# A change to a kernel

A Trainium2 kernel in Tile for eight cores. Each change is traced through the code before it is run; then its result is given, and at the end why.

## The inputs

From the reference program:

~~~python
kernel_name = 'mk_decoder_preln_d1_seqx_r8_e9571b'
~~~

The reference program's inputs, by name, type and shape, before any split over the cores:

~~~text
x: bfloat16 [16, 64, 128]
ctx_768: bfloat16 [16, 64, 96]
L0_attn_Wq: bfloat16 [128, 128]
L0_attn_bq: bfloat16 [128]
L0_attn_Wk: bfloat16 [128, 128]
L0_attn_bk: bfloat16 [128]
L0_attn_Wv: bfloat16 [128, 128]
L0_attn_bv: bfloat16 [128]
L0_attn_Wo: bfloat16 [128, 128]
L0_attn_bo: bfloat16 [128]
L0_xattn_Wq: bfloat16 [128, 512]
L0_xattn_Wk: bfloat16 [96, 512]
L0_xattn_Wv: bfloat16 [96, 512]
L0_xattn_Wo: bfloat16 [512, 128]
L0_xattn_bo: bfloat16 [128]
L0_ffn_gate_w: bfloat16 [128, 8]
L0_ffn_exp_gate: bfloat16 [8, 128, 176]
L0_ffn_exp_up: bfloat16 [8, 128, 176]
L0_ffn_exp_down: bfloat16 [8, 176, 128]
L0_ffn_sh_gate: bfloat16 [2, 128, 176]
L0_ffn_sh_up: bfloat16 [2, 128, 176]
L0_ffn_sh_down: bfloat16 [2, 176, 128]
~~~

## The kernel

This version passes the check below.

~~~python
import numpy as np
import ml_dtypes
from concourse import mybir
import concourse.bass as bass
AF = mybir.ActivationFunctionType
ALU = mybir.AluOpType
AX = mybir.AxisListType
BF = mybir.dt.bfloat16
F32 = mybir.dt.float32
F16 = mybir.dt.float16
I32 = mybir.dt.int32
ALLC = ("core_a", "core_b", "hbm")
def input_shard_spec():
    return {"x": (ALLC, None, None), "ctx_768": (ALLC, None, None)}
def _consts():
    p = np.arange(128)
    ident = np.eye(128, dtype=np.float32)
    dim = p % 8
    inv = 1.0 / 10000.0 ** (2.0 * (dim // 2) / 8.0)
    pos = (p % 64)[None, :]
    ang = inv[:, None] * pos
    cos = np.cos(ang)
    sin = np.sin(ang) * np.where(dim % 2 == 0, -1.0, 1.0)[:, None]
    mask = np.zeros((128, 4, 128), np.float32)
    for j in range(4):
        mask[(p // 8) % 4 == j, j, :] = 1.0
    ones32 = np.zeros((128, 2, 32), np.float32)
    for hp in range(2):
        for i2 in range(2):
            c0 = 16 * i2 + 8 * hp
            ones32[64 * hp:64 * hp + 64, i2, c0:c0 + 8] = 1.0
    bones = np.zeros((128, 128), np.float32)
    bones[:64, :64] = 1.0
    bones[64:, 64:] = 1.0
    ones2 = np.zeros((128, 2), np.float32)
    ones2[:64, 0] = 1.0
    ones2[64:, 1] = 1.0
    bf = ml_dtypes.bfloat16
    cstb = np.concatenate([bones, ones32.reshape(128, 64), mask.reshape(128, 512), ones2], axis=1).astype(bf)
    trig = np.concatenate([cos, sin], axis=1).astype(np.float32)
    return cstb, trig, ident
def kernel(tc, ins, outs):
    nc = tc.nc
    out = outs[0]
    V, S, G, T, Y = nc.vector, nc.scalar, nc.gpsimd, nc.tensor, nc.sync
    cstb_np, trig_np, idf_np = _consts()
    cstb_d = nc.inline_tensor(cstb_np, name="kcstb")
    idf_d = nc.inline_tensor(idf_np, name="kidf")
    trig_d = nc.inline_tensor(trig_np, name="ktrig")
    def after(later, earlier):
        tc.add_manual_dep(later.ins, earlier.ins.name,
                          mybir.DependencyInfo(mybir.DependencyClass.NoSync, mybir.DependencyReason.DATA),
                          reason="order")
    with tc.sbuf_pool(name="sb", bufs=1) as sb, tc.psum_pool(name="ps", bufs=1) as ps:
        def st(shape, dt=BF, name=None, tag=None):
            return sb.tile(list(shape), dt, name=name, tag=tag or name)
        def bank(k, shape, name, n=1):
            return ps.tile(list(shape), F32, name=name, offset=2048 * k)
        x = st([128, 128], BF, "x")
        cstb = st([128, 706], BF, "cstb")
        idf = st([128, 128], F32, "idf")
        trig = st([128, 2, 128], F32, "trig")
        wqk = st([128, 2, 128], BF, "wqk")
        wvo = st([128, 2, 128], BF, "wvo")
        bcol = st([128, 5], BF, "bcol")
        ctx = st([128, 96], BF, "ctx")
        xwq = st([128, 512], BF, "xwq")
        xwk = st([96, 512], BF, "xwk")
        xwv = st([96, 512], BF, "xwv")
        xwo = st([128, 4, 128], BF, "xwo")
        gw = st([128, 8], BF, "gw")
        wg = st([128, 8, 176], BF, "wg")
        wgB = st([128, 8, 64], BF, "wgB")
        wuB = st([128, 8, 64], BF, "wuB")
        wu = st([128, 8, 176], BF, "wu")
        sg = st([128, 384], BF, "sg")
        su = st([128, 384], BF, "su")
        wdA = st([128, 8, 128], BF, "wdA")
        wdB = st([128, 8, 128], BF, "wdB")
        sdn = st([128, 3, 128], BF, "sdn")
        def col(k, src):
            return dict(out=bcol[:, k:k + 1], in_=ins[src][:].unsqueeze(1), allow_slow_non_contiguous=True)
        S.preload_act_table_set("natural_log_exp_and_others")
        Y.dma_start(out=x[:], in_=ins["x"][:].flatten_outer_dims())
        S.dma_start(out=wqk[:, 0, :], in_=ins["L0_attn_Wq"][:])
        Y.dma_start(out=wqk[:, 1, :], in_=ins["L0_attn_Wk"][:])
        S.dma_start(**col(0, "L0_attn_bq"))
        Y.dma_start(**col(1, "L0_attn_bk"))
        Y.dma_start(out=trig[:].rearrange("p a f -> p (a f)"), in_=trig_d[:])
        Y.dma_start(out=cstb[:], in_=cstb_d[:])
        Y.dma_start(out=wvo[:, 0, :], in_=ins["L0_attn_Wv"][:])
        Y.dma_start(out=wvo[:, 1, :], in_=ins["L0_attn_Wo"][:])
        Y.dma_start(out=ctx[:], in_=ins["ctx_768"][:].flatten_outer_dims())
        Y.dma_start(out=xwk[:], in_=ins["L0_xattn_Wk"][:])
        Y.dma_start(out=xwv[:], in_=ins["L0_xattn_Wv"][:])
        Y.dma_start(out=xwq[:], in_=ins["L0_xattn_Wq"][:])
        Y.dma_start(out=xwo[:], in_=ins["L0_xattn_Wo"][:].rearrange("(c p) e -> p c e", p=128))
        V32 = st([128, 2, 8, 32], F16, "V32")
        Kbd = st([128, 4, 2, 2, 64], F16, "Kbd")
        Vbd = st([128, 2, 4, 2, 64], F16, "Vbd")
        onef = st([128, 128], F32, "onef")
        isw_t = st([128, 2, 128], BF, "isw")
        cen = st([128, 128], BF, "cen")
        half = st([128, 128], BF, "half")
        avg = st([128, 128], BF, "avg")
        epst = st([128, 1], F32, "epst")
        shift = st([128, 256], BF, "shift")
        m8b = st([128, 8], F32, "m8b")
        ident = isw_t[:, 0, :]
        swap = isw_t[:, 1, :]
        isw = isw_t[:].rearrange("p a f -> p (a f)")
        G.memset(onef[:], 1.0)
        id_i = G.affine_select(out=ident, in_=onef[:], pattern=[[-1, 128]], base=0, channel_multiplier=1,
                        compare_op=ALU.is_equal, fill=0.0)
        wz = st([128, 512], BF, "wz")
        V.memset(avg[:], 1.0 / 128.0)
        V.memset(wz[:], 0.0)
        V.memset(epst[:], 1e-5)
        eh = float(np.float32(1e-5).astype(ml_dtypes.bfloat16))
        el = float(np.float32(1e-5 - eh).astype(ml_dtypes.bfloat16))
        erow = st([1, 3, 128], BF, "erow")
        V.memset(erow[:, 0, :], eh)
        V.memset(erow[:, 1, :], el)
        V.memset(erow[:, 2, :], 1.0)
        V.memset(shift[:], -56.5)
        V.memset(Kbd[:], 0.0)
        id2 = ident.rearrange("p (a b) -> p a b", b=2)
        sw2 = swap.rearrange("p (a b) -> p a b", b=2)
        V.tensor_copy(sw2[:, :, 0], id2[:, :, 1])
        sw_i = V.tensor_copy(sw2[:, :, 1], id2[:, :, 0])
        for k, src in ((2, "L0_attn_bv"), (3, "L0_attn_bo"), (4, "L0_xattn_bo")):
            after(G.dma_start(**col(k, src)), id_i)
        after(G.dma_start(out=gw[:], in_=ins["L0_ffn_gate_w"][:]), id_i)
        after(G.dma_start(out=idf[:], in_=idf_d[:]), id_i)
        after(G.memset(V32[:], 0.0), id_i)
        G.tensor_scalar_add(cen[:], ident, -1.0 / 128.0)
        after(G.memset(Vbd[:], 0.0), id_i)
        G.tensor_scalar_mul(half[:], ident, 0.5)
        for t, v in ((m8b[:], 3.0e38), (wgB[:, :, 48:64], 0.0), (wuB[:, :, 48:64], 0.0), (sg[:, 352:384], 0.0), (su[:, 352:384], 0.0),
                     (wdB[:], 0.0)):
            after(G.memset(t, v), id_i)
        Y.dma_start(out=wg[:], in_=ins["L0_ffn_exp_gate"][:].rearrange("e d f -> d e f"))
        Y.dma_start(out=wu[:], in_=ins["L0_ffn_exp_up"][:].rearrange("e d f -> d e f"))
        Y.dma_start(out=sg[:, 0:352].rearrange("p (e f) -> p e f", e=2), in_=ins["L0_ffn_sh_gate"][:].rearrange("e d f -> d e f"))
        Y.dma_start(out=su[:, 0:352].rearrange("p (e f) -> p e f", e=2), in_=ins["L0_ffn_sh_up"][:].rearrange("e d f -> d e f"))
        ed = ins["L0_ffn_exp_down"]
        Y.dma_start(out=wdA[:], in_=ed[:, 0:128, :].rearrange("e f d -> f e d"))
        Y.dma_start(out=wdB[0:48, 0::2, :], in_=ed[0::2, 128:176, :].rearrange("e f d -> f e d"))
        Y.dma_start(out=wdB[64:112, 1::2, :], in_=ed[1::2, 128:176, :].rearrange("e f d -> f e d"))
        sdf = ins["L0_ffn_sh_down"][:].rearrange("e f d -> (e f) d")
        Y.dma_start(out=sdn[:, 0:2, :], in_=sdf[0:256, :].rearrange("(c f) d -> f c d", f=128))
        Y.dma_start(out=sdn[0:96, 2, :], in_=sdf[256:352, :])
        G.tensor_copy(wgB[:, :, 0:48], wg[:, :, 128:176])
        G.tensor_copy(wuB[:, :, 0:48], wu[:, :, 128:176])
        bones = cstb[:, 0:128]
        ones32 = cstb[:, 128:192].rearrange("p (i c) -> p i c", i=2)
        mask = cstb[:, 192:704].rearrange("p (j s) -> p j s", j=4)
        ones2 = cstb[:, 704:706]
        def bbc(k, n):
            return bcol[:, k:k + 1].to_broadcast([128, n])
        def warm(n, cols, bk, prev):
            d = bank(bk, [128, 512], f"warm{bk}")
            for _ in range(n):
                m = T.matmul(d[:, 0:cols], lhsT=avg[:], rhs=wz[:, 0:cols], start=True, stop=True)
                if prev is not None:
                    after(m, prev)
                prev = m
            return prev
        s6 = st([128, 6], F32, "s6")
        mv = st([128, 2], F32, "mv")
        ln1 = st([128, 1], F32, "ln1")
        r1 = st([128, 1], F32, "r1")
        xn = st([128, 128], F16, "xn")
        xnT = st([128, 128], F16, "xnT")
        after(V.bn_stats(s6[:], x[:]), sw_i)
        V.bn_aggr(mv[:], s6[:])
        S.activation(ln1[:], mv[:, 1:2], AF.Ln, bias=epst[:])
        S.activation(r1[:], ln1[:], AF.Exp, scale=-0.5)
        V.tensor_scalar(xn[:], x[:], mv[:, 0:1], r1[:], ALU.subtract, ALU.mult)
        pw = bank(0, [128, 4, 128], "pw")
        w_i = warm(5, 448, 6, None)
        after(T.matmul(pw[:, 0:2, :], lhsT=wqk[:, 0, :], rhs=isw, start=True, stop=True), w_i)
        pw_i = T.matmul(pw[:, 2:4, :], lhsT=wqk[:, 1, :], rhs=isw, start=True, stop=True)
        wT = st([128, 4, 128], BF, "wT")
        S.copy(wT[:], pw[:])
        pt = bank(2, [128, 128], "pt")
        pt_i = T.matmul(pt[:], lhsT=xn[:], rhs=ident, start=True, stop=True)
        after(pt_i, warm(1, 448, 6, pw_i))
        S.copy(xnT[:], pt[:])
        pqk = [bank(3, [128, 2, 128], "pqk"), bank(0, [128, 2, 128], "pqr")]
        bqk = bcol[:, 0:2].unsqueeze(2).to_broadcast([128, 2, 128])
        after(T.matmul(pqk[0][:], lhsT=ident, rhs=bqk, start=True, stop=False, skip_group_check=True), pt_i)
        qk_i = T.matmul(pqk[1][:], lhsT=swap, rhs=bqk, start=True, stop=False, skip_group_check=True)
        for r in range(2):
            for k in range(2):
                m = T.matmul(pqk[r][:, k, :], lhsT=wT[:, 2 * k + r, :], rhs=xnT[:], start=False, stop=True,
                             skip_group_check=True)
                after(m, qk_i)
                qk_i = m
        t1 = st([128, 2, 128], F16, "t1")
        t2 = st([128, 2, 128], F16, "t2")
        qkr = st([128, 2, 128], F16, "qkr")
        V.tensor_mul(t1[:], pqk[0][:], trig[:, 0:1, :].to_broadcast([128, 2, 128]))
        V.tensor_mul(t2[:], pqk[1][:], trig[:, 1:2, :].to_broadcast([128, 2, 128]))
        V.tensor_add(qkr[:], t1[:], t2[:])
        qe = st([128, 4, 128], F16, "qe")
        qe_i = V.tensor_mul(qe[:], qkr[:, 0:1, :].to_broadcast([128, 4, 128]), mask)
        pvo = bank(1, [128, 4, 128], "pvo")
        sc_first = []
        w_i = qk_i
        for gg in range(2):
            sc = bank(4 + 2 * gg, [128, 2, 512], f"sc{gg}")
            sc_first.append(sc)
            for g2 in range(2):
                m = T.matmul(sc[:, g2, 0:256], lhsT=avg[:], rhs=shift[:], start=True, stop=False,
                             skip_group_check=True)
                after(m, w_i)
                w_i = m
        after(T.matmul(pvo[:, 0, :], lhsT=wvo[:, 0, :], rhs=ident, start=True, stop=True), w_i)
        T.matmul(pvo[:, 1, :], lhsT=wvo[:, 1, :], rhs=ident, start=True, stop=True)
        T.matmul(pvo[:, 2, :], lhsT=wvo[:, 1, :], rhs=cen[:], start=True, stop=True)
        T.matmul(pvo[:, 3, :], lhsT=x[:], rhs=ident, start=True, stop=True)
        wvoT = st([128, 2, 128], BF, "wvoT")
        woc = st([128, 128], F16, "woc")
        xT = st([128, 128], BF, "xT")
        S.copy(wvoT[:], pvo[:, 0:2, :])
        S.copy(woc[:], pvo[:, 2, :])
        S.copy(xT[:], pvo[:, 3, :])
        pv = bank(2, [128, 2, 128], "pv")
        for hp in range(2):
            for b in range(2):
                T.matmul(pv[64 * hp:64 * hp + 64, b, :], lhsT=bbc(2, 64), rhs=ident,
                         start=(b == 0), stop=False, skip_group_check=True)
        for b in range(2):
            for hp in range(2):
                pv_i = T.matmul(pv[64 * hp:64 * hp + 64, b, :], lhsT=xnT[:, 64 * b:64 * b + 64], rhs=wvoT[:, 0, :],
                                start=False, stop=True, skip_group_check=True)
        pv5 = pv[:].rearrange("p b (g i h d) -> p b g i h d", g=4, i=2, h=2)
        for hp in range(2):
            for i2 in range(2):
                c0 = 16 * i2 + 8 * hp
                dst, src = V32[64 * hp:64 * hp + 64, :, i2::2, c0:c0 + 8], pv5[64 * hp:64 * hp + 64, :, :, i2, hp, :]
                v32_i = V.tensor_copy(dst, src)
                after(v32_i, qe_i)
        pctx = bank(0, [96, 128], "pctx")
        T.matmul(pctx[:], lhsT=ctx[:], rhs=ident, start=True, stop=True)
        ctxT = st([96, 128], BF, "ctxT")
        S.copy(ctxT[:], pctx[:])
        kv_i = []
        pk = bank(0, [128, 4, 2, 64], "pk")
        for c in range(4):
            kv_i.append(T.matmul(pk[:, c], lhsT=xwk[:, 128 * c:128 * c + 128], rhs=ctxT[:], start=True, stop=True))
        for hp in range(2):
            after(V.tensor_copy(Kbd[64 * hp:64 * hp + 64, :, :, hp, :], pk[64 * hp:64 * hp + 64]), v32_i)
        pxv = bank(3, [128, 2, 4, 64], "pxv")
        xwv4 = xwv[:].rearrange("p (c h d) -> p c h d", c=4, h=2)
        for b in range(2):
            for hp in range(2):
                kv_i.append(T.matmul(pxv[64 * hp:64 * hp + 64, b], lhsT=ctxT[:, 64 * b:64 * b + 64],
                                     rhs=xwv4[:, :, hp, :], start=True, stop=True))
        xws = st([128, 4], F32, "xws")
        xwoc = st([128, 4, 128], F16, "xwoc")
        yout = st([128, 128], BF, "yout")
        ysafe = st([128, 128], BF, "ysafe")
        onec = st([128, 1], BF, "onec")
        G.memset(onec[:], 1.0)
        flag = st([1, 1], I32, "flag")
        def submax(sc, k, X):
            sbt = st([128, 128], F32, "smx" + X)
            V.tensor_copy(sbt[:], sc)
            ptr = bank(k, [128, 128], "ptr")
            T.transpose(ptr[:], sbt[:], idf[:])
            mx = st([128, 2], F32, "mx" + X)
            V.reduce_max(mx[:], ptr[:].rearrange("p (h t) -> p h t", h=2), AX.X)
            nm = st([128, 2, 64], BF, "nm" + X)
            V.tensor_scalar_mul(nm[:], mx[:].unsqueeze(2).to_broadcast([128, 2, 64]), -1.0)
            T.matmul(sc, lhsT=nm[:].rearrange("p h t -> p (h t)"), rhs=ident, start=False, stop=True,
                     skip_group_check=True)
        def tail(safe):
            X = "s" if safe else ""
            if safe:
                S.preload_act_table_set("natural_log_exp_and_others")
            P = st([128, 4, 2, 2, 64], BF, "P" + X)
            for gg in range(2):
                sc = bank(4 + 2 * gg, [128, 2, 512], f"sc{gg}s") if safe else sc_first[gg]
                for g2 in range(2):
                    g = 2 * gg + g2
                    o4 = sc[:, g2, 0:256].rearrange("p (i b s) -> p i b s", i=2, b=2)
                    for hp in range(2):
                        for b in range(2):
                            sc_i = T.matmul(o4[64 * hp:64 * hp + 64, :, b, :],
                                     lhsT=qkr[32 * g:32 * g + 32, 1, 64 * b:64 * b + 64],
                                     rhs=qe[32 * g:32 * g + 32, hp::2, 64 * b:64 * b + 64],
                                     start=(safe and b == 0), stop=True, skip_group_check=True)
                            if not safe:
                                after(sc_i, pv_i)
                    if safe:
                        for k in range(2):
                            submax(sc[:, g2, 128 * k:128 * k + 128], 2, X)
                S.activation(P[:, 2 * gg:2 * gg + 2].rearrange("p g i b s -> p g (i b s)"),
                             sc[:, :, 0:256], AF.Exp, scale=8.0 ** -0.5)
            if not safe:
                for k_i in kv_i:
                    after(k_i, sc_i)
            oz = bank(4, [128, 128], "oz")
            oo = bank(2, [128, 128], "oo")
            for gg in range(2):
                for g in (2 * gg, 2 * gg + 1):
                    for i2 in range(2):
                        oz_i = T.matmul(oz[32 * g:32 * g + 32, :], lhsT=ones32[:, i2, :], rhs=P[:, g, i2],
                                 start=(i2 == 0), stop=(i2 == 1), skip_group_check=True, tile_position=(0, 32 * g))
                for g in (2 * gg, 2 * gg + 1):
                    for b in range(2):
                        for i2 in range(2):
                            after(T.matmul(oo[32 * g:32 * g + 32, 64 * b:64 * b + 64], lhsT=V32[:, b, 2 * g + i2, :],
                                           rhs=P[:, g, i2, b, :], start=(b == 0 and i2 == 0), stop=(i2 == 1),
                                           skip_group_check=True, tile_position=(0, 32 * g)), oz_i)
            rz = st([128, 128], F32, "rz" + X)
            S.activation(oz[:], oz[:], AF.Ln)
            S.activation(rz[:], oz[:], AF.Exp, scale=-1.0)
            oT = st([128, 128], F16, "oT" + X)
            oT_i = V.tensor_mul(oT[:], oo[:], rz[:])
            pc = bank(1, [128, 128], "pc")
            def add_pc(first, w, r, stop=False):
                return T.matmul(pc[:], lhsT=w, rhs=r, start=first, stop=stop, skip_group_check=True)
            nT_i = [None]
            norm_i = [None]
            norm_v = [None]
            pvars = {}
            def eps_init(sfx, bk, prev):
                pvars[sfx] = bank(bk, [128, 128], "pvar" + sfx)
                for k in range(2):
                    prev2 = T.matmul(pvars[sfx][:], lhsT=erow[:, 2, :], rhs=erow[:, k, :], start=(k == 0), stop=False,
                                     skip_group_check=True)
                    after(prev2, prev)
                return prev2
            def norm(sfx, wb, prev):
                sq = st([128, 128], BF, "sq" + sfx)
                S.activation(sq[:], pc[:], AF.Square)
                pvar = pvars[sfx]
                v_i = T.matmul(pvar[:], lhsT=avg[:], rhs=sq[:], start=False, stop=True, skip_group_check=True)
                norm_v[0] = v_i
                after(v_i, prev)
                if not safe:
                    if sfx[0] == "2":
                        after(v_i, warm(1, 448, wb, prev))
                    norm_i[0] = warm(3, 480, wb, v_i)
                r = st([128, 128], F32, "r" + sfx)
                S.activation(pvar[:], pvar[:], AF.Ln)
                e = S.activation(r[:], pvar[:], AF.Exp, scale=-0.5)
                nT = st([128, 128], F16, "nT" + sfx)
                nT_i[0] = V.tensor_mul(nT[:], pc[:], r[:])
                return nT, e
            add_pc(True, cen[:], xT[:])
            add_pc(False, cen[:], bbc(3, 128))
            pc_i = add_pc(False, woc[:], oT[:], True)
            if not safe:
                for hp in range(2):
                    vb_i = V.tensor_copy(Vbd[64 * hp:64 * hp + 64, :, :, hp, :], pxv[64 * hp:64 * hp + 64])
                    after(vb_i, oT_i)
                zs = bank(0, [128, 24], "zs")
                for b in range(2):
                    for i in range(8):
                        zs_i = T.matmul(zs[64 * b:64 * b + 64, 2 * i:2 * i + 2], lhsT=P[:, i // 2, i % 2, b, :],
                                        rhs=ones2, start=(i == 0), stop=True, skip_group_check=True)
                after(pc_i, warm(1, 384, 7, eps_init("2", 6, zs_i)))
            else:
                eps_init("2s", 6, pc_i)
            xq_i = [None, None]
            n2T, _ = norm("2" + X, 7, pc_i)
            xq = st([128, 4, 128], F16, "xq" + X)
            for c in range(4):
                pq = bank((3, 7, 6, 2)[c], [128, 128], f"pq{c}")
                pq_i = T.matmul(pq[:], lhsT=xwq[:, 128 * c:128 * c + 128], rhs=n2T[:], start=True, stop=True)
                if not safe and c == 0:
                    after(pq_i, norm_i[0])
                if c % 2 == 0:
                    S.copy(xq[:, c, :], pq[:])
                else:
                    xq_i[1] = V.tensor_copy(xq[:, c, :], pq[:])
            w_i = None if safe else warm(2, 288, 5, pq_i)
            xs = [bank(4 + k, [128, 256], f"xs{k}") for k in range(2)]
            xz = [bank(6 + k, [128, 256], f"xz{k}") for k in range(2)]
            xPs = [st([128, 2, 2, 64], BF, f"xP{k}" + X) for k in range(2)]
            for cc in range(2):
                for c2 in range(2):
                    for b in range(2):
                        xs_i = T.matmul(xs[cc][:, 128 * c2 + 64 * b:128 * c2 + 64 * b + 64],
                                        lhsT=Kbd[:, 2 * cc + c2, b].rearrange("p h t -> p (h t)"),
                                        rhs=xq[:, 2 * cc + c2, 64 * b:64 * b + 64], start=(c2 == 0 and b == 0), stop=True,
                                        skip_group_check=True)
                        if not safe:
                            after(xs_i, w_i)
                if safe:
                    for k in range(2):
                        submax(xs[cc][:, 128 * k:128 * k + 128], 2, X)
                S.activation(xPs[cc][:].rearrange("p c b s -> p (c b s)"), xs[cc][:], AF.Exp, scale=0.125)
            xoT = [st([128, 2, 128], F16, f"xoT{k}" + X) for k in range(2)]
            w_i = None if safe else warm(2, 288, 2, xs_i)
            for cc in range(2):
                xz_i = T.matmul(xz[cc][:], lhsT=bones, rhs=xPs[cc][:], start=True, stop=True)
                if not safe:
                    after(xz_i, w_i)
            xrz = [st([128, 256], F32, f"xrz{k}" + X) for k in range(2)]
            for cc in range(2):
                S.activation(xz[cc][:], xz[cc][:], AF.Ln)
            for cc in range(2):
                xP = xPs[cc]
                xo = bank(2 if cc == 0 else 3, [128, 2, 2, 64], f"xo{cc}")
                for c2 in range(2):
                    for b in range(2):
                        xo_i = T.matmul(xo[:, c2, b, :], lhsT=Vbd[:, b, 2 * cc + c2].rearrange("p h d -> p (h d)"),
                                        rhs=xP[:, c2, b, :], start=True, stop=True)
                        after(xo_i, xz_i)
                S.activation(xrz[cc][:], xz[cc][:], AF.Exp, scale=-1.0)
                xm_i = V.tensor_mul(xoT[cc][:].rearrange("p c s -> p (c s)"), xo[:].rearrange("p c b s -> p (c b s)"),
                                    xrz[cc][:])
            if not safe:
                for c in range(4):
                    for b in range(2):
                        k = 16 + 2 * c
                        after(T.matmul(zs[64 * b:64 * b + 64, k:k + 2], lhsT=xPs[c // 2][:, c % 2, b, :], rhs=ones2,
                                       start=False, stop=True, skip_group_check=True), xo_i)
            if not safe:
                after(V.reduce_sum(xws[:], xwo[:], AX.X), xq_i[1])
                V.scalar_tensor_tensor(xwoc[:], xws[:].unsqueeze(2).to_broadcast([128, 4, 128]), -1.0 / 128.0,
                                       xwo[:], ALU.mult, ALU.add)
            eps_init("3" + X, 4, xo_i)
            add_pc(False, cen[:], bbc(4, 128))
            for c in range(4):
                pc_i = add_pc(False, xwoc[:, c, :], xoT[c // 2][:, c % 2, :], c == 3)
            ysum = bank(5, [128, 128], "ysum")
            T.matmul(ysum[:], lhsT=ident, rhs=x[:], start=True, stop=False)
            T.matmul(ysum[:], lhsT=bbc(3, 128), rhs=ident, start=False, stop=False)
            T.matmul(ysum[:], lhsT=bbc(4, 128), rhs=ident, start=False, stop=False)
            T.matmul(ysum[:], lhsT=oT[:], rhs=wvoT[:, 1, :], start=False, stop=False)
            for c in range(4):
                ys_i = T.matmul(ysum[:], lhsT=xoT[c // 2][:, c % 2, :], rhs=xwo[:, c, :], start=False, stop=False)
                after(ys_i, pc_i)
            if not safe:
                zlo = st([128, 24], F32, "zlo")
                zok = st([128, 24], BF, "zok")
                after(V.tensor_single_scalar(zlo[:], zs[:], 1.0e-18, ALU.is_ge), xm_i)
                V.scalar_tensor_tensor(zok[:], zs[:], 1.0e18, zlo[:], ALU.is_le, ALU.mult)
            n3T, e3 = norm("3" + X, 7, ys_i)
            if not safe:
                zc = bank(0, [1, 24], "zc")
                after(T.matmul(zc[:], lhsT=onec[:], rhs=zok[:], start=True, stop=True), norm_v[0])
                zm = st([1, 1], F32, "zm")
                V.tensor_reduce(zm[:], zc[:], AX.X, ALU.add)
                V.tensor_copy(flag[:], zm[:])
            tl = S.preload_act_table_set("silu_and_others")
            after(tl, e3)
            pl = bank(4, [128, 8], "pl")
            pl_i = T.matmul(pl[:], lhsT=n3T[:], rhs=gw[:], start=True, stop=True)
            if not safe:
                after(pl_i, norm_i[0])
            lg = st([128, 8], F32, "lg" + X)
            lg2 = st([128, 8], F32, "lg2" + X)
            m8 = st([128, 8], F32, "m8" + X)
            nb = st([128, 1], F32, "nb" + X)
            sel = st([128, 8], F32, "sel" + X)
            th = st([128, 8], F32, "th" + X)
            lgc = st([128, 8], F32, "lgc" + X)
            w = st([128, 8], F32, "w" + X)
            V.tensor_copy(lg[:], pl[:])
            V.max(m8[:], lg[:])
            nb_i = V.tensor_scalar(nb[:], m8[:, 0:1], m8[:, 1:2], -0.5, ALU.add, ALU.mult)
            G.tensor_copy(m8b[:, 0:2], m8[:, 0:2])
            G.tensor_scalar_add(lgc[:], lg[:], nb[:])
            def quad(t, e):
                return t[:, e:e + 2, :].rearrange("p e f -> p (e f)")
            chunks = [([wg[:, e, 0:128], wg[:, e + 1, 0:128], quad(wgB, e)],
                       [wu[:, e, 0:128], wu[:, e + 1, 0:128], quad(wuB, e)]) for e in range(0, 8, 2)]
            chunks.append(([sg[:, 128 * k:128 * k + 128] for k in range(3)],
                           [su[:, 128 * k:128 * k + 128] for k in range(3)]))
            pg = [None] * 5
            pu = [None] * 5
            ob = [None] * 8
            obq = [None] * 4
            sl = [st([128, 3, 128], BF, f"sl{q}" + X) for q in range(5)]
            hh = [st([128, 3, 128], BF, f"hh{q}" + X) for q in range(5)]
            swq = [st([128, 2, 128], BF, f"swq{q}" + X) for q in range(4)]
            swt = [swq[e // 2][:, e % 2, :] for e in range(8)]
            last = {"pe": pl_i, "act": tl, "dve": nb_i}
            def seq(eng, i):
                if last[eng] is not None:
                    after(i, last[eng])
                last[eng] = i
                return i
            def gate(q):
                pg[q] = bank((2, 3, 6)[q % 3], [128, 3, 128], f"pg{q}")
                for k in range(3):
                    seq("pe", T.matmul(pg[q][:, k, :], lhsT=chunks[q][0][k], rhs=n3T[:], start=True, stop=True))
                if q == 2:
                    seq("act", S.activation(th[:], lgc[:], AF.Tanh))
                seq("act", S.activation(sl[q][:], pg[q][:], AF.Silu))
            def up(q):
                pu[q] = bank((7, 0, 1)[q % 3], [128, 3, 128], f"pu{q}")
                for k in range(3):
                    seq("pe", T.matmul(pu[q][:, k, :], lhsT=chunks[q][1][k], rhs=n3T[:], start=True, stop=True))
                if q == 0:
                    u0 = st([128, 3, 128], BF, "u0" + X)
                    seq("dve", V.tensor_copy(u0[:], pu[0][:]))
                    seq("dve", V.match_replace(lg2[:], m8b[:], lg[:], -3.0e38))
                    seq("dve", V.tensor_mul(hh[0][:], u0[:], sl[0][:]))
                    seq("dve", V.tensor_tensor(sel[:], lg[:], lg2[:], ALU.not_equal))
                else:
                    seq("dve", V.tensor_mul(hh[q][:], pu[q][:], sl[q][:]))
                if q == 2:
                    seq("dve", V.scalar_tensor_tensor(w[:], th[:], 1.0, sel[:], ALU.add, ALU.mult))
            def down(q):
                o = bank((4, 6, 2, 3)[q], [128, 2, 128], f"ob{q}")
                for k in range(2):
                    e = 2 * q + k
                    ob[e] = o[:, k, :]
                    obq[q] = o
                    seq("pe", T.matmul(ob[e], lhsT=hh[q][:, k, :], rhs=wdA[:, e, :], start=True, stop=False,
                                       skip_group_check=True))
                    seq("pe", T.matmul(ob[e], lhsT=hh[q][:, 2, :], rhs=wdB[:, e, :], start=False, stop=True,
                                       skip_group_check=True))
            def scaled(e, eng):
                we = w[:, e:e + 1]
                if eng == "one":
                    seq("dve", V.tensor_scalar_mul(swt[e], ob[e], we))
                elif eng == "act":
                    seq("act", S.activation(swt[e], ob[e], AF.Copy, scale=we))
                else:
                    seq("dve", V.tensor_mul(swq[e // 2][:], obq[e // 2][:],
                                            w[:, e:e + 2].unsqueeze(2).to_broadcast([128, 2, 128])))
            def total(e, stop=False):
                seq("pe", T.matmul(ysum[:], lhsT=half[:], rhs=swt[e], start=False, stop=stop))
            for q in range(3):
                gate(q)
                up(q)
            gate(3)
            gate(4)
            up(3)
            down(0)
            up(4)
            down(1)
            scaled(0, "act")
            scaled(1, "act")
            down(2)
            scaled(2, "act")
            scaled(3, "act")
            down(3)
            total(0)
            total(1)
            scaled(4, "act")
            scaled(5, "one")
            scaled(6, "dve")
            for k in range(3):
                m = 96 if k == 2 else 128
                seq("pe", T.matmul(ysum[:], lhsT=hh[4][0:m, k, :], rhs=sdn[0:m, k, :], start=False, stop=False))
            total(2)
            total(3)
            total(4)
            total(5)
            total(6)
            total(7, True)
            if safe:
                S.copy(ysafe[:], ysum[:])
                G.tensor_copy(yout[:], ysafe[:])
            else:
                S.copy(yout[:], ysum[:])
        tail(False)
        rv = nc.values_load(flag[0:1, 0:1])
        with tc.If(rv < 3072):
            tail(True)
        every = st([128, 8, 128], BF, "every")
        with tc.collective(replica_groups=[list(range(8))], shared_outs=[every[:]], sems=1) as cc:
            (recv,) = cc.sems
            cc.remote_dma_broadcast_einops(every[:].rearrange("p b f -> p (b f)"), yout[:], remote_sem=recv, repeat="R (a b) f -> S (R a) (b f)", sizes={"b": 8})
            cc.wait_inc(recv, 16, acquire=[every[:]])
        Y.dma_start(out=out[:].flatten_outer_dims().rearrange("(p b) f -> p b f", b=8), in_=every[:])
~~~

## The check

Each version is built for the chip and then run in the instruction-level simulator with its race detector on. The run must end, and the outputs must be finite and agree with the reference within bounds. A version can fail by a data race, a semaphore race, a deadlock, NaN or inf, wrong values, a read of memory that it has not written, or a refusal by the build. The simulator fills memory that was never written with NaN and refuses most reads of bytes that still belong to an earlier tile. Tile gives a tile its slot at its first write; tiles of one tag take their slots in the order in which the code first writes them, while other ready work may be reordered; a deadlock over slots is found when the kernel is built.

## Change 1, to the kernel above

~~~diff
--- before.py
+++ after.py
@@ -481,7 +481,7 @@
             sl = [st([128, 3, 128], BF, f"sl{q}" + X) for q in range(5)]
             hh = [st([128, 3, 128], BF, f"hh{q}" + X) for q in range(5)]
             swq = [st([128, 2, 128], BF, f"swq{q}" + X) for q in range(4)]
-            swt = [swq[e // 2][:, e % 2, :] for e in range(8)]
+            swt = [swq[e // 2][:, e % 2, :] if e > 5 else st([128, 128], BF, f"swt{e}" + X)[:] for e in range(8)]
             last = {"pe": pl_i, "act": tl, "dve": nb_i}
             def seq(eng, i):
                 if last[eng] is not None:
@@ -502,13 +502,13 @@
                 if q == 0:
                     u0 = st([128, 3, 128], BF, "u0" + X)
                     seq("dve", V.tensor_copy(u0[:], pu[0][:]))
+                    seq("dve", V.tensor_mul(hh[0][:], u0[:], sl[0][:]))
                     seq("dve", V.match_replace(lg2[:], m8b[:], lg[:], -3.0e38))
-                    seq("dve", V.tensor_mul(hh[0][:], u0[:], sl[0][:]))
-                    seq("dve", V.tensor_tensor(sel[:], lg[:], lg2[:], ALU.not_equal))
+                    G.tensor_tensor(sel[:], lg[:], lg2[:], ALU.not_equal)
                 else:
                     seq("dve", V.tensor_mul(hh[q][:], pu[q][:], sl[q][:]))
                 if q == 2:
-                    seq("dve", V.scalar_tensor_tensor(w[:], th[:], 1.0, sel[:], ALU.add, ALU.mult))
+                    G.scalar_tensor_tensor(w[:], th[:], 1.0, sel[:], ALU.add, ALU.mult)
             def down(q):
                 o = bank((4, 6, 2, 3)[q], [128, 2, 128], f"ob{q}")
                 for k in range(2):
@@ -548,17 +548,17 @@
             total(0)
             total(1)
             scaled(4, "act")
+            scaled(6, "dve")
             scaled(5, "one")
-            scaled(6, "dve")
             for k in range(3):
                 m = 96 if k == 2 else 128
                 seq("pe", T.matmul(ysum[:], lhsT=hh[4][0:m, k, :], rhs=sdn[0:m, k, :], start=False, stop=False))
             total(2)
             total(3)
             total(4)
-            total(5)
             total(6)
-            total(7, True)
+            total(7)
+            total(5, True)
             if safe:
                 S.copy(ysafe[:], ysum[:])
                 G.tensor_copy(yout[:], ysafe[:])
~~~

### Trace

1. The diff, hunk by hunk.
 - `swt`: entries 0..5 become six new `[128,128]` BF tiles, tags `swt0`..`swt5` plus X; entries 6 and 7 stay as halves of `swq[3]`.
 - `up(0)`: `hh[0]` multiply moves ahead of `match_replace`; `sel` moves from V to G and leaves the `seq` chain.
 - `up(2)`: `w` moves from V to G and leaves the chain.
 - Tail end: `scaled(6, "dve")` now precedes `scaled(5, "one")`; the totals run 2, 3, 4, 6, 7, 5, and `stop` moves from 7 to 5.

2. Who writes each `swt` entry? `scaled(0..4, "act")` writes `swt[0]`..`swt[4]`, `scaled(5, "one")` writes `swt[5]`, each a full 128x128 tile. `scaled(6, "dve")` writes `swq[3][:]` from `obq[3]`, shape `[128,2,128]`, with `w[:, 6:8]` broadcast, so it fills `swt[6]` and `swt[7]`. The totals read 0..7 once each, each under the name that was written. Every entry has its producer.

3. `swq[0]`..`swq[2]` are still created but now have neither writer nor reader. Can an unused tile block anything? A slot is given at first write, so these take none, and no line reads them. Nothing waits for them.

4. Tags: does `swt{e}` with X collide between the two tails? X is "" or "s", so `swt0` and `swt0s` differ, with bufs=1 and one tile each. No tag is reused, hence no slot wait. Growth is 6 x 256 bytes per tail.

5. The DVE chain in `up(0)`: `nb_i` -> u0 copy -> `hh[0]` multiply -> `match_replace` -> `hh[1]` multiply. `hh[0]` needs `sl[0]`, a Silu on ACT after `tl` and the PE matmuls of `gate(0)`. Does that Silu wait on `lg2` or `sel`? No, it reads `pg[0]` only. `match_replace` needs `lg` and `m8b`; G fills `m8b[:, 0:2]` from `m8`, and the rest was memset to 3.0e38. No edge leads back.

6. Could the G work close a cycle? `sel` needs `match_replace`. `w` needs `sel` and `th`; `th` is ACT after `lgc`, which G computes before from `lg` and `nb`. If `sel` were placed ahead of `lgc` on G, it would wait for DVE, which at that point needs Silu 0, not `th`. In code order `lgc` is already earlier. `hh[2]` on DVE no longer waits for `w`. The graph is acyclic.

7. Are the G operands legal? `lg`, `lg2`, `sel`, `th`, `w` are all F32 SBUF tiles of 8 columns, so the PSUM ban the Trainium skill states for GpSimd is not touched. `not_equal` and a `scalar_tensor_tensor` with immediate 1.0 are elementwise forms; the Trainium skill does not list whether the latter exists on this engine. This remains a small open risk for the build.

8. Ordering once `seq` is gone: was that chain the only protection of `sel` and `w`? `after` adds NoSync edges only; data dependencies are tracked per tile by Tile. Thus `lg2` V->G, `th` ACT->G and `w` G->ACT and G->V each get a wait. `sel` to `w` on G is a tracked data dependency too; it stays on the same partitions, and the Trainium skill's stale-read warning concerns partitions written by a different Q7 core. Values: `sel` is 1 where the two top logits were replaced, and `w = (th + 1) * sel`, unchanged.

9. Banks at the end: `ob2` is in bank 2, `ob3` in bank 3. `scaled(4)` on ACT and `scaled(5)` on DVE both read bank 2, inside one tile `o`; Tile serializes two engines within a bank. `scaled(6)` reads bank 3 after `down(3)` stops. DVE order hh4 -> scaled 6 -> scaled 5: each needs only PE results issued before `total(0)`, so PE waiting in `total(4)` cannot block them.

10. The `ysum` group in bank 5: it opens with the `ident` matmul `start=True`, and all later ones accumulate. `total(5, True)` is now last on the `seq` chain and carries the stop; `total(7)` has stop False. `S.copy(yout)` reads after it. The sum is the same eight terms reordered, in FP32.

11. Weighing: the riskiest new access is the G write of `w` read by ACT and DVE, closed by Tile's tracked dependency on `w`. The remaining doubt is acceptance of `G.scalar_tensor_tensor` by the build. No line leads to a fault, so the forecast is a pass.

Verdict before the run: it passes the check (chance of passing: 84 in 100).

### Result

The version was refused by the build.

~~~text
AssertionError: tensor_tensor on nc.gpsimd: not_equal with in0 dt.float32, in1 dt.float32 and out dt.float32 has no Pool-engine datapath: with a floating-point out the Pool engine runs only pow, or add, subtract and mult on floating-point inputs (neuron-cc: NCC_IBIR766 "the Pool engine only supports pow/add/subtract/mult for float TensorTensor", or NCC_IXCG966 / NCC_IXCG083 when in0 is a 32- or 64-bit integer); use nc.vector.tensor_tensor
~~~

## Trying a fix

The message refuses `tensor_tensor on nc.gpsimd`: `not_equal` with both inputs and the output in `float32`. With a floating-point output the Pool engine runs only `pow`, or `add`, `subtract` and `mult` on floating-point inputs. The call is `G.tensor_tensor(sel[:], lg[:], lg2[:], ALU.not_equal)` in `up(0)`; `lg`, `lg2` and `sel` are all `F32` tiles. The change set this off by moving that line from `V` to `G`. The repair has to run the comparison on an engine that has it, after `match_replace` and before `w`. The message names `nc.vector.tensor_tensor`, so that one line returns to the `dve` chain behind `match_replace`. No other `G.tensor_tensor` is printed. The moved `w` line uses only `add` and `mult`, is a different instruction and is not named, so it stays on `G`.

~~~diff
--- before.py
+++ after.py
@@ -505,5 +505,5 @@
                     seq("dve", V.tensor_mul(hh[0][:], u0[:], sl[0][:]))
                     seq("dve", V.match_replace(lg2[:], m8b[:], lg[:], -3.0e38))
-                    G.tensor_tensor(sel[:], lg[:], lg2[:], ALU.not_equal)
+                    seq("dve", V.tensor_tensor(sel[:], lg[:], lg2[:], ALU.not_equal))
                 else:
                     seq("dve", V.tensor_mul(hh[q][:], pu[q][:], sl[q][:]))
~~~

The comparison again uses the form and engine of the passing version, and `w` on `G` gets a tracked wait for `sel`. The `dve` chain becomes u0 copy, `hh[0]`, `match_replace`, `sel`, `hh[1]`, with no edge back. The main risk is that the build stopped before `G.scalar_tensor_tensor` and may refuse that too; its operators `add` and `mult` speak for it. The reordered totals and the new `swt` tiles add no wait cycle. Chance of passing: 74 in 100.

The patched version was refused by the build.

~~~text
ValueError: I-552: Engine Pool is invalid for TensorScalarPtr instruction. Must be DVE. A scalar_tensor_tensor runs only on the Vector engine (DVE), and the compiler refuses the program. Use nc.vector.scalar_tensor_tensor
~~~

### A second try, on top of the first

The run shows the first fault gone: `not_equal` is no longer refused, and a second fault that it hid now shows. The message says that Engine Pool is invalid for the `TensorScalarPtr` instruction and that a `scalar_tensor_tensor` runs only on the Vector engine, so the instruction itself is refused, whatever its operators. The line is `G.scalar_tensor_tensor(w[:], th[:], 1.0, sel[:], ALU.add, ALU.mult)` in `up(2)`, which the change moved from `V`. The other calls of that name are on `V`. A repair has to compute `(th + 1) * sel` with accepted instructions. Returning the line to `V` would do, but would put `w` back in the `dve` chain. Two steps keep it on `G`: `tensor_scalar_add`, which the passing kernel uses there, and a `tensor_tensor` with `mult`, which the first message allows on floating-point operands.

~~~diff
--- before.py
+++ after.py
@@ -509,5 +509,6 @@
                     seq("dve", V.tensor_mul(hh[q][:], pu[q][:], sl[q][:]))
                 if q == 2:
-                    G.scalar_tensor_tensor(w[:], th[:], 1.0, sel[:], ALU.add, ALU.mult)
+                    G.tensor_scalar_add(w[:], th[:], 1.0)
+                    G.tensor_tensor(w[:], w[:], sel[:], ALU.mult)
             def down(q):
                 o = bank((4, 6, 2, 3)[q], [128, 2, 128], f"ob{q}")
~~~

Both instructions stay within what the Pool engine accepts, on `F32` SBUF tiles. The product is the same because `sel` is 0 or 1. Tile tracks the intermediate `w`, both steps cover the same partitions, and every scaling reads `w` after the second. No tile or space is added. What remains is the risk of a third fault, such as a wait over the reordered `scaled` and `total` calls, for which the code gives no sign. Chance of passing: 88 in 100.

The patched version passed the check.

The run confirms that the build accepts both repairs together and that the check passes; the patched version was not run on a chip. The patch cures both refusals for the check. It gives up one part of the change, `sel` on `G` outside the `dve` chain, while `w` stays on `G` in two instructions. Sending the fused `w` line back to `V` was the other place to mend; no run tested it.

## Why change 1 failed

Two rules decide the case, and both come from the messages. A two-tensor operation on Pool is limited by its operator when the output is floating-point, and a comparison is outside the list. The fused `scalar_tensor_tensor` is limited by its instruction: it belongs to the Vector engine whatever operators it carries. Before the change both lines stood on `V`, and that engine choice is what protected them.

On a chip. The build refuses this version, so no program exists and nothing reaches a chip.

The trace in hindsight. Step 7 went wrong on the comparison. It noted the `F32` tiles and then called `not_equal` one of the "elementwise forms", checking only that no operand lay in PSUM. That the Pool engine has a float compare of two tensors was assumed. Its doubt about `G.scalar_tensor_tensor` was sound, as the second refusal shows, but step 7 itself called it small, and step 11 carried no doubt about the comparison and wrongly concluded that no line leads to a fault.

The kernel before the change gave a hint for both lines. Its two-tensor float work and every `scalar_tensor_tensor` stood on `V`, while `G` had memsets, copies, `affine_select` and scalar add or multiply. Neither new line had a precedent on `G`. The printed code does not state what Pool accepts; the messages supply it. The patched version shows that the scalar add and a two-tensor `mult` on `F32` tiles are accepted there.

Step 9 has a small slip: it says that each of hh4, scaled 6 and scaled 5 needs only PE results, although the `hh[4]` multiply also needs `sl[4]` from ACT, and both scalings also need `w` from `G`. Step 6 has another: it says that `hh[2]` no longer waits for `w`, but in the earlier chain the `hh[2]` multiply was issued before `w`; the multiply that followed `w` was that of `hh[3]`. Neither slip changes anything here.

To carry over. When an operation moves from Vector to Pool, check the instruction and its ALU operator against the operand dtypes as well as the memory: by the messages, a float-output `tensor_tensor` on Pool takes only pow, or add, subtract and mult on floating-point inputs, so a `tensor_tensor` comparison into a float tile has to stay on Vector, and a `scalar_tensor_tensor` runs on Vector alone, even with add and mult.
